# A change to a kernel

A Trainium2 kernel in raw Bass. Each change is traced through the code before it is run; then its result is given, and at the end why.

## The inputs

From the reference program:

~~~python
kernel_name = 'mk_xattn_ffn_d2_seqx_r4_1d46a8'
~~~

The reference program's inputs, by name, type and shape:

~~~text
x: float32 [2, 1024, 256]
ctx_1024: float32 [2, 77, 256]
fside_1x1xSxS2_0: float32 [1, 1, 1024, 77]
mask_BxSxS2_if1: int32 [2, 1024, 77]
L0_xattn_Wq: float32 [256, 256]
L0_xattn_Wk: float32 [256, 256]
L0_xattn_Wv: float32 [256, 256]
L0_xattn_Wo: float32 [256, 256]
L0_ffn_router_w: float32 [32, 256]
L0_ffn_router_bias: float32 [32]
L0_ffn_gate_w: float32 [32, 128, 256]
L0_ffn_up_w: float32 [32, 128, 256]
L0_ffn_down_w: float32 [32, 256, 128]
L0_ffn_sgate_w: float32 [512, 256]
L0_ffn_sup_w: float32 [512, 256]
L0_ffn_sdown_w: float32 [256, 512]
L1_xattn_Wq: float32 [256, 256]
L1_xattn_bq: float32 [256]
L1_xattn_Wk: float32 [256, 256]
L1_xattn_bk: float32 [256]
L1_xattn_Wv: float32 [256, 256]
L1_xattn_bv: float32 [256]
L1_xattn_Wo: float32 [256, 256]
L1_xattn_bo: float32 [256]
L1_ffn_gate_w: float32 [8, 256]
L1_ffn_gate_b: float32 [8]
L1_ffn_expert_bias: float32 [8]
L1_ffn_w1: float32 [8, 256, 1024]
L1_ffn_b1: float32 [8, 1024]
L1_ffn_w2: float32 [8, 1024, 256]
L1_ffn_b2: float32 [8, 256]
~~~

## The kernel

This version passes the check below. Parts that the changes do not touch are left out, as marked.

~~~python
from contextlib import ExitStack
import concourse.bass as bass
import numpy as np
from concourse import mybir
F32 = mybir.dt.float32
BF16 = mybir.dt.bfloat16
I32 = mybir.dt.int32
U32 = mybir.dt.uint32
ALU = mybir.AluOpType
ACT = mybir.ActivationFunctionType
AX = mybir.AxisListType
P = 128
B, S, D = 2, 1024, 256
S2 = 77
N = B * S
NT = N // P
# ... lines 17 to 21 left out
H, DH = 16, 16
HG = 4
NG = H // HG
PC = (H * S2 + P - 1) // P
LASTROWS = H * S2 - (PC - 1) * P
VC = DH + 1
E0, TOPK, F0 = 32, 4, 128
FS = 512
# ... lines 30 to 34 left out
TILES0 = (N * TOPK - E0) // P + E0
# ... lines 36 to 41 left out
HEAD0 = [P * c // S2 for c in range(PC)]
# ... lines 43 to 48 stand in the diff
def need(eng, sem, n):
    if not isinstance(n, int) or n > 0:
# ... lines 51 to 53 left out
def turns(tiles, v, n=4):
    return (tiles - v + n - 1) // n
def build(nc, A):
    ctx = ExitStack()
    with ctx:
        def sb(name, shape, dt=F32):
            return ctx.enter_context(nc.sbuf_tensor(name, shape, dt))
        def sem(name):
            return ctx.enter_context(nc.semaphore(name))
        def cut(region, at, shape, dt=F32):
            n = int(np.prod(shape))
            words = n if dt in (F32, I32, U32) else (n + 1) // 2
            v = region[:, at:at + words]
            if dt != F32:
                v = v.bitcast(dt)
            if len(shape) > 1:
                names = "abcd"[:len(shape)]
                v = v.rearrange(f"p ({' '.join(names)}) -> p {' '.join(names)}",
                                **dict(zip(names, shape)))
            return v, at + words
        v_rows = [nc.dram_tensor(f"v_rows{l}", (B, H * S2, DH), F32).ap() for l in range(2)]
        xn_d = [nc.dram_tensor(f"normed{l}", (N, D), F32).ap() for l in range(2)]
# ... lines 76 to 78 left out
        R2 = sb("R2", [P, E1 * FC1 * D])
        X = sb("X", [P, NT * D])
        U = sb("U", [P, UW])
        gu_w, _ = cut(R1, 0, (KC, E0, 2 * F0))
# ... lines 83 to 87 left out
        sgu_w, o = cut(R2, o, (KC, 2 * FS))
        sdown_w, o = cut(R2, o, (FS // P, D))
# ... lines 90 to 92 left out
        kbd, vbd, bias = [None, None], [None, None], [None, None]
        kbd[0], o = cut(R2, o, (B * KC, HG, S2))
        vbd[0], o = cut(R2, o, (B * PC, 3 * VC))
        bias[0], o = cut(R2, o, (TB, S2))
        assert o <= E1 * FC1 * D
        w2_w, _ = cut(R2, 0, (E1, FC1, D))
        x, _ = cut(X, 0, (NT, D))
# ... lines 100 to 104 left out
        bias[1], o = cut(U, o, (NT, S2))
        temp_at = o
# ... lines 107 to 110 left out
        yg, _ = cut(R1, 2 * KC * F1, (NYG * TOPK, D))
# ... lines 112 to 138 left out
        b2_b, _ = cut(R1, 2 * KC * F1 + NYG * TOPK * D, (E1, D))
# ... lines 140 to 150 left out
        hs = [None, None]
        o = temp_at
        hs[0], o = cut(U, o, (FS,))
        hs[1], o = cut(U, o, (FS,))
        th, o = cut(U, o, (FS,))
        hsT, o = cut(U, o, (FS // P, P))
# ... lines 157 to 175 left out
        ident = sb("ident", [P, P])
        tri = sb("tri", [P, P], BF16)
        ones16 = sb("ones16", [P, P], BF16)
        iota = sb("iota", [P, P])
        iota_e = iota[:, 0:E0]
        iota16 = sb("iota16", [P, P], BF16)
# ... lines 182 to 194 left out
        xT = sb("xT", [P, KC, P])
        xrT = sb("xrT", [P, KC, P])
# ... lines 197 to 206 left out
        m8 = [sb(f"m8_{i}", [P, 8]) for i in range(2)]
# ... lines 208 to 216 stand in the diff
        for i in range(4):
            if i == 3:
                at = o
            v, at = cut(R2, at, (TOPK, P), BF16)
            oh_row.append(v)
            v, at = cut(R2, at, (TOPK, 2, PLAN0), BF16)
            oh_tile.append(v)
        o = at
        tile_i, o = cut(R2, o, (NT * TOPK,), I32)
        row_i, o = cut(R2, o, (NT * TOPK,), I32)
# ... lines 227 to 236 stand in the diff
        er, o = cut(U, o, (NT,))
        rk = sb("rk", [P, NT * TOPK])[:, :]
# ... lines 239 to 242 left out
        idx_all = sb("idx_all", [P, PLAN0], I32)
# ... lines 244 to 249 left out
        plan_e = sb("plan_e", [1, PLAN0], I32)
        y0 += [xr[0][:, :], xr[1][:, :]]
# ... lines 252 to 258 stand in the diff
        phases = [0]
        def phase_barrier(eng, k):
            eng.drain().then_inc(phase_end, 1)
            eng.wait_ge(phase_end, 5 * k)
# ... lines 263 to 271 left out
        bias_in = [sem("bias0_in"), sem("bias1_in")]
# ... lines 273 to 288 left out
        AT, ATL = Sems("at"), [Sems(f"at{l}", gath=NYG) for l in range(2)]
        RT, RTL = Sems("rt", saved=2), [Sems("rt0"), Sems("rt1")]
        R0, R1S = RTL
        SH = Sems("sh", rows=4, gu_mm=2)
        EX = [Sems("ex0", gath=NXG, out=4), Sems("ex1", gath=4, gath3=2, out=4)]
        block = ctx.enter_context(nc.Block())
        place = [0]
# ... lines 296 to 307 left out
        def par(j, n=2):
            return (place[0] + j) % n
        def attention_steps(step, last=NT + 2):
# ... lines 311 to 325 stand in the diff
            steps(eng, step, -5, E1, PLAN1 - 8, TILES1 - 1, 4)
        def load_expert(eng, regs, i, v, ne):
            if isinstance(i, int) and i < E1 and ne == E1:
# ... lines 329 to 339 left out
        def on(t, j, tiles=NT):
            return not isinstance(t, int) or 0 <= t + j < tiles
# ... lines 342 to 358 left out
        def _(sp):
# ... lines 360 to 373 left out
            sp.dma_start(sgu_w, A["sgu"]).then_inc(shared_in, 16)
            sp.dma_start(sdown_w, A["sdown"]).then_inc(shared_in, 16)
            for name in ("Wk", "Wv", "Wq", "Wo"):
                sp.dma_start(attn_w[1][name], A[f"L1_{name}"]).then_inc(attn_in[1], 16)
# ... lines 378 to 384 stand in the diff
                e = bass.ds(k * EP, EP)
                save_rows(sp, 0, 2 * k, 0)
                sp.dma_start(gu_w[:, :, e, :], A["gu"][:, :, e, :]).then_inc(experts0_in, 16)
# ... lines 388 to 399 left out
            sp.dma_start(down_w[:, E0 - EP:, :], A["down"][:, E0 - EP:, :]).then_inc(experts0_in, 16)
            sp.wait_ge(RT["xt_mm"], NT)
            for u in range(2):
# ... lines 403 to 411 stand in the diff
                sp.wait_ge(EX[0]["y"], i + 1)
                sp.dma_start(y_d[bass.ds(i * P, P), :], y0[par(0, 4)]).then_inc(EX[0]["out"][par(0, 4)], 16)
# ... lines 414 to 420 stand in the diff
                             x[:, bass.ds(t, 1), :].rearrange("p a n -> p (a n)")).then_inc(RTL[1]["x_saved"], 16)
# ... lines 422 to 427 stand in the diff
                            sp.wait_ge(AT[(None, "q_mm", "pv_mm", "ot_mm")[g]], NT + t + (None, 5, 3, 3)[g])
                        if t < 2:
                            e = 4 * t + g
                            sp.dma_start(b2_b[:, e], A["b2"][:, e].partition_broadcast(P)).then_inc(b12_in, 16)
# ... lines 432 to 438 left out
            def first_weights(i):
                if on(i, 0, TILES1):
# ... lines 441 to 443 left out
                    need(sp, EX[1]["h_mm"], 2 * (i - 1))
# ... lines 445 to 451 stand in the diff
            tri_f = chosen[:, 0:2 * P // E0, :].rearrange("p t e -> p (t e)").bitcast(F32)
            pool.dma_start(tri_f, A["tri"]).then_inc(tri_in, 16)
            pool.wait_ge(tri_in, 16)
            nc.gpsimd.tensor_copy(tri[:, :], tri_f)
            def attention(l):
                T, TL = AT, ATL[l]
                def step(t):
# ... lines 459 to 493 left out
            pool.wait_ge(R0["idx_all"], 1)
            for i in range(TILES0):
# ... lines 496 to 502 stand in the diff
                pool.wait_ge(RT["saved"][u], 16 * NT)
            pool.wait_ge(R1S["x_saved"], 16 * NT)
            pool.wait_ge(R0["idx_all"], 2)
# ... lines 506 to 508 left out
            def rows(i):
# ... lines 510 to 518 left out
            for s in range(-4, TILES1):
# ... lines 520 to 523 left out
                if on(s, 0, TILES1):
# ... lines 525 to 531 stand in the diff
            act.wait_ge(kv_w_in, 32)
            act.dma_start(x[:, FIRST:, :], A["x"][:, FIRST:, :]).then_inc(x_rest_in, 16)
# ... lines 534 to 540 left out
            def attention(l):
# ... lines 542 to 557 left out
                def step(t):
# ... lines 559 to 562 left out
                    if on(t, 2):
# ... lines 564 to 569 stand in the diff
                        ins = exps(t, n, 0)
# ... lines 571 to 595 left out
                    if on(t, 0):
                        act.wait_ge(T["ot_mm"], n + 1)
                        act.activation(oT[:, :, :].rearrange("p c n -> p (c n)"), bank[7][:, 0:D],
                                       ACT.Copy).then_inc(T["ot"], 1)
# ... lines 600 to 608 stand in the diff
                T, n = AT, 2 * NT - 1
                act.wait_ge(T["pt_mm"], 3 * n + 2)
                act.activation(pT[:, 4:8, :].rearrange("p c n -> p (c n)"), bank[6][:, :], ACT.Copy).then_inc(T["pt"], 1)
# ... lines 612 to 615 left out
                act.activation(oT[:, :, :].rearrange("p c n -> p (c n)"), bank[7][:, 0:D], ACT.Copy).then_inc(T["ot"], 1)
                for m in (n, n + 1):
# ... lines 618 to 638 stand in the diff
                if on(s, 3, TILES0):
                    act.wait_ge(X0["xt_mm"], s + 4)
# ... lines 641 to 645 left out
                if on(s, 2, TILES0):
                    act.wait_ge(X0["h_mm"], s + 3)
                    need(act, X0["h"], s + 1)
                    act.activation(th0[u], bank[2 + u][:, 0:F0], ACT.Silu).then_inc(X0["th"], 1)
# ... lines 650 to 656 stand in the diff
            act.activation(list1, bank[0][:, 0:P], ACT.Copy).then_inc(R1S["listed"], 1)
            X1 = EX[1]
            def experts1(s):
# ... lines 660 to 666 left out
                if on(s, 1, TILES1):
# ... lines 668 to 670 left out
                    for c in range(FC1 // 2):
                        ins = act.activation(hT1[v][:, c, :], bank[1 + 2 * v][:, c * P:(c + 1) * P], ACT.Relu,
# ... lines 673 to 679 stand in the diff
        def _(pe):
            def keep_busy(n, b=7):
                for _ in range(n):
                    pe.matmul(bank[b][:, :], ones16[:, :], ones16[:, 0:1].to_broadcast([P, 512]), start=True, stop=True)
# ... lines 684 to 686 left out
            def kv_v_mm(l):
                K, W = KV, attn_w[l]
                if l == 0:
                    pe.wait_ge(kv_w_in, 32)
                else:
                    pe.wait_ge(attn_in[1], 16 * 6)
                for b in range(B):
                    for c in range(KC):
                        mm = pe.matmul(kv_v[l][b], ctxT[:, c, b * S2:(b + 1) * S2], W["Wv"][:, c, :],
                                       start=(c == 0), stop=(c == KC - 1))
                    mm.then_inc(K["v_mm"], 1)
            def kv_k_mm(l):
                K, W = KV, attn_w[l]
                if l == 1:
                    pe.wait_ge(K["v_sb"], 2 * B)
                for m in range(KC):
                    for c in range(KC):
                        mm = pe.matmul(kv_k[l][m], W["Wk"][:, c, m * P:(m + 1) * P], ctxT[:, c, :],
                                       start=(c == 0), stop=(c == KC - 1))
                    mm.then_inc(K["k_mm"], 1)
# ... lines 707 to 709 left out
            def attention(l):
# ... lines 711 to 748 left out
                def weigh(t, n):
# ... lines 750 to 752 left out
                    for c in range(PC):
                        if c in (0, 4, 8):
                            pe.wait_ge(T["pt"], 3 * n + c // 4 + 1)
                        rows = P if c < PC - 1 else LASTROWS
# ... lines 757 to 782 left out
                def step0(t):
# ... lines 784 to 804 left out
                    if on(t, 2):
                        if t == -2:
                            pe.wait_ge(KV["v_sb"], B)
                            pe.wait_ge(KV["k_bd"], B * KC)
# ... lines 809 to 815 stand in the diff
# ... lines 816 to 821 left out
# ... lines 822 to 828 stand in the diff
                    n, u = t + NT, par(0)
                    TL = ATL[1]
# ... lines 831 to 833 left out
                    if on(t, 2):
# ... lines 835 to 840 stand in the diff
                        pe.wait_ge(T["ot"], n)
                    if on(t, -3):
                        pe.wait_ge(TL["chosen"], t - 2)
# ... lines 844 to 866 left out
                    if on(t, -1):
                        pe.wait_ge(RT["xn"], n)
                        if on(t, 2):
# ... lines 870 to 877 stand in the diff
                def turned(c, dst):
                    rows = min(P, H * S2 - c * P)
                    return pe.transpose(dst[0:rows, :], sc[u][:, c * P:c * P + rows], ident[:, :])
                def pv(c):
                    rows = P if c < PC - 1 else LASTROWS
# ... lines 883 to 963 left out
            def ranks():
                dst = bank[7][:, :].rearrange("p (t e) -> p t e", t=NT)
                pe.wait_ge(RT["planned"], 1)
                pe.matmul(dst, tri[:, :], chosen[:, :, :], start=True, stop=True, skip_group_check=True)
                for t in range(NT - 1):
                    mm = pe.matmul(dst[:, t + 1:, :], ones16[:, :],
                                   chosen[:, t:t + 1, :].to_broadcast([P, NT - 1 - t, E0]),
# ... lines 971 to 977 stand in the diff
                                   stop=(t == NT - 1))
# ... lines 979 to 985 stand in the diff
# ... lines 986 to 1003 left out
            def pick_rows1():
# ... lines 1005 to 1067 stand in the diff
            pe_experts = [pe.alloc_register(f"pe_expert{i}") for i in range(8)]
            def experts0(s):
# ... lines 1070 to 1091 left out
                if on(s, 0, TILES0):
# ... lines 1093 to 1095 left out
                    pe.matmul(bank[6 + u][:, 0:D], hT0[u], down_w[:, bass.ds(e, 1), :].rearrange("p a n -> p (a n)"),
                              start=True, stop=True).then_inc(X0["dn_mm"], 1)
                if on(s, 5, PLAN0) and (s + 5) % 4 == 0 or s == -3:
# ... lines 1099 to 1113 stand in the diff
            X1 = EX[1]
            pe.wait_ge(w2_in, 16 * 4 * E1)
            def experts1(s):
# ... lines 1117 to 1137 left out
                if on(s, 0, TILES1):
# ... lines 1139 to 1142 left out
                    for c in range(FC1):
                        if c == 0:
                            pe.wait_ge(X1["h"], s + 1)
                        if c == FC1 // 2:
                            pe.wait_ge(X1["ht"], s + 1)
                        mm = pe.matmul(bank[6 + u][:, 0:D], hT1[u][:, c, :],
                                       w2_w[:, bass.ds(e, 1), c, :].rearrange("p a n -> p (a n)"),
# ... lines 1150 to 1156 stand in the diff
                return (t + j) % TB
# ... lines 1158 to 1170 left out
            def values_of_ctx1():
                K = KV
                dve.memset(vf, 0.0).then_inc(K["vf_zero"], 1)
                dve.wait_ge(attn_in[1], 16 * 6)
                dve.tensor_scalar(bq4[:, :], bqk[:, 0, :], DH ** -0.5, None, ALU.mult).then_inc(K["bq"], 1)
                for b in range(B):
                    dve.wait_ge(K["v_mm"], 2 * B)
                    dve.tensor_tensor(v_sb[0:S2, b, :], kv_v[1][b], bv_b[0:S2, :], ALU.add).then_inc(K["v_sb"], 1)
            def keys(l):
                K = KV
                dve.wait_ge(consts_in, 16 * CONSTS)
                for m in range(KC):
                    dve.wait_ge(K["k_mm"], 2 * KC if l else m + 1)
                    if m:
                        dve.wait_ge(K["k_bd"], B * (KC * l + m))
                    dve.tensor_scalar(k_sb, kv_k[l][m], bqk[:, 1, m:m + 1] if l else 0.0, None,
                                      ALU.add).then_inc(K["k_sb"], 1)
                    dve.wait_ge(K["k_sb"], KC * l + m + 1)
                    for b in range(B):
                        dve.tensor_tensor(kbd[l][:, b * KC + m],
                                          k_sb[:, b * S2:(b + 1) * S2].unsqueeze(1).to_broadcast([P, HG, S2]),
                                          mask_k[:, :].unsqueeze(2).to_broadcast([P, HG, S2]),
                                          ALU.mult).then_inc(K["k_bd"], 1)
            def values(l, lo, hi):
                K = KV
                dve.wait_ge(K["v_back"], 16 * 2 * B * (l + 1))
                for i in range(lo, hi):
                    c = i % PC
                    v4 = vbd[l][:, i, :].rearrange("p (j d) -> p j d", j=3)
                    dve.tensor_tensor(v4[:, :, 0:DH], vf[:, i:i + 1, :].to_broadcast([P, 3, DH]),
# ... lines 1201 to 1206 stand in the diff
                    dve.wait_ge(x_in, 16)
                if l == 1:
                    dve.wait_ge(bias_in[1], 16)
# ... lines 1210 to 1236 left out
                def step(t):
                    n = t + NT * l
                    ne, nk = (E0, E1)[l], (TOPK, 1)[l]
# ... lines 1240 to 1245 stand in the diff
                        values(0, 0, PC)
                    if l == 0 and isinstance(t, int) and t == 1:
# ... lines 1248 to 1253 left out
                        dve.tensor_tensor(ohr1, bank[7][:, RK1:RK1 + E1], oh1[par(-3)], ALU.mult).then_inc(TL["ohr"], 1)
# ... lines 1255 to 1293 left out
                    if l == 1 and on(t, -3):
                        dve.wait_ge(TL["rank"], t - 2)
                        dve.scalar_tensor_tensor(out=slot[:, bass.ds(t - 3, 1)], in0=ef[:, bass.ds(t - 3, 1)],
                                                 scalar=float(N), in1=rk[:, 0:1], op0=ALU.mult,
                                                 op1=ALU.add).then_inc(TL["slot"], 1)
# ... lines 1299 to 1304 stand in the diff
                                          ALU.is_equal).then_inc(TL["chosen"], 1)
# ... lines 1306 to 1353 left out
                    elif l == 1 and on(t, 4):
# ... lines 1355 to 1363 stand in the diff
                T, TL, n = AT, ATL[1], 2 * NT - 1
# ... lines 1365 to 1369 left out
                    dve.tensor_tensor(ohr1, bank[b][:, RK:RK + E1], oh1[k % 2], ALU.mult).then_inc(TL["ohr"], 1)
# ... lines 1371 to 1385 left out
                    dve.tensor_copy(ef[:, k:k + 1], i8[k % 2][:, 0:1]).then_inc(RT["ef"], 1)
# ... lines 1387 to 1486 left out
                dve.tensor_tensor(first1, first1, own_e, ALU.mult).then_inc(plan, 1)
                dve.wait_ge(plan, 2)
# ... lines 1489 to 1508 stand in the diff
                dve.wait_ge(planned, m + 1)
# ... lines 1510 to 1517 left out
            def plan0():
                planned = RT["planned"]
                dve.wait_ge(RT["c_mm"], 1)
                tile_counts(E0, bank[7][:, 0:E0], 0)
                dve.tensor_tensor(later[:, :], part_id[:, :].to_broadcast([P, E0]), end[:, :],
                                  ALU.is_ge).then_inc(planned, 1)
                dve.wait_ge(planned, 5)
                dve.tensor_reduce(past, later[:, :], AX.X, ALU.add).then_inc(planned, 1)
                dve.tensor_tensor(first_tile[:, :], end[:, :], cntf[:, :], ALU.subtract).then_inc(R0["chain"], 1)
                dve.wait_ge(planned, 6)
# ... lines 1528 to 1553 stand in the diff
                dve.wait_ge(R0["split"], 2)
                need(dve, R0["placed_mm"], t - 3)
                for j in range(TOPK):
                    a = t * TOPK + j
                    dve.tensor_scalar(oh_row[t % 4][:, j, :], iota16[:, :], row_f[:, a:a + 1], None, ALU.is_equal)
                    dve.tensor_scalar(oh_tile[t % 4][:, j, 0, :], iota16[:, 0:PLAN0], tile_f[:, a:a + 1],
                                      part_id[:, 0:1], ALU.is_equal, ALU.mult)
                    ins = dve.tensor_scalar(oh_tile[t % 4][:, j, 1, :], iota16[:, 0:PLAN0], tile_f[:, a:a + 1],
                                            float(P * t), ALU.is_equal, ALU.mult)
                ins.then_inc(R0["one_hot"], 1)
# ... lines 1564 to 1570 stand in the diff
                split = R0["split"]
                dve.wait_ge(ATL[1]["slot"], hi)
                dve.tensor_scalar(hi_i[:, lo:hi], slot[:, lo:hi], P.bit_length() - 1, None,
# ... lines 1574 to 1604 left out
            def weights():
                w3 = wgt[:, :].rearrange("p (t j) -> p t j", t=NT)
                dve.wait_ge(RTL[0]["exp"], 1)
                dve.tensor_reduce(es, w3, AX.X, ALU.add).then_inc(RTL[0]["weighing"], 1)
                dve.wait_ge(RTL[0]["weighing"], 1)
# ... lines 1610 to 1649 stand in the diff
                if isinstance(s, int) and s == 0:
                    dve.wait_ge(bias_in[1], 16)
                    dve.tensor_scalar(bias[1], bias[1].bitcast(I32), 0.0, MASKED, ALU.is_equal,
# ... lines 1653 to 1655 left out
                if on(s, 2, TILES0):
                    dve.wait_ge(X0["th"], s + 3)
                    dve.tensor_tensor(h0[u], th0[u], bank[2 + u][:, F0:2 * F0], ALU.mult).then_inc(X0["h"], 1)
                if on(s, 0, TILES0):
                    dve.wait_ge(X0["dn_mm"], s + 1)
# ... lines 1661 to 1667 stand in the diff
            rows1()
            X1 = EX[1]
# ... lines 1670 to 1672 left out
            def experts1(s):
# ... lines 1674 to 1688 left out
                if on(s, 0, TILES1):
# ... lines 1690 to 1692 left out
                    dve.tensor_tensor(y1[u], bank[6 + u][:, 0:D], b2_b[:, bass.ds(e, 1), :].rearrange("p a n -> p (a n)"),
                                      ALU.add).then_inc(X1["y"], 1)
                    dve.wait_ge(X1["y"], s + 1)
# ... lines 1696 to 1702 stand in the diff
    return {
        "ident": np.eye(P, dtype=np.float32),
# ... lines 1705 to 1709 left out
        "iota": np.tile(np.arange(P, dtype=np.float32), (P, 1)),
# ... lines 1711 to 1752 left out
~~~

## The check

Each version is built for the chip and then run in the instruction-level simulator with its race detector on. The run must end, and the outputs must be finite and agree with the reference within bounds. A version can fail by a data race, a semaphore race, a deadlock, NaN or inf, wrong values, a read of memory that it has not written, or a refusal by the build. The simulator fills memory that was never written with NaN and refuses most reads of bytes that still belong to an earlier tile.

## Change 1, to the kernel above

~~~diff
--- before.py
+++ after.py
@@ -43,6 +43,7 @@
 UW = 11600
 NXG = 6
 NYG = 4
+ND = 12
 NOH = NT
 TEMP_END = 9276
 VF_BACK = 632
@@ -208,9 +209,8 @@
         i8 = [sb(f"i8_{i}", [P, 8], U32) for i in range(2)]
         ef = sb("ef", [P, NT * TOPK])
         at_r2 = E0 * D + KC * 2 * FS + FS // P * D
-        oh, o = cut(R2, at_r2, (NT * TOPK, E0), BF16)
-        ohr, o = cut(R2, o, (NT * TOPK, E0))
-        pair, _ = cut(R2, o - NT * TOPK * E0, (2, NT, E0))
+        oh, _ = cut(U, temp_at - NT * S2, (NT * TOPK, E0), BF16)
+        ohr, o = cut(R2, at_r2, (NT * TOPK, E0))
         place_of, o = cut(R2, o, (NT, E0))
         oh_row, oh_tile = [], []
         at = o - NT * E0 - NT * TOPK * E0
@@ -227,10 +227,21 @@
         tile_f, o = cut(R2, o, (NT * TOPK,))
         row_f, o = cut(R2, o, (NT * TOPK,))
         assert o <= E1 * FC1 * D
+        o = at_r2
+        hsd = [None, None]
+        hsd[0], o = cut(R2, o, (FS,))
+        hsd[1], o = cut(R2, o, (FS,))
+        thd, o = cut(R2, o, (FS,))
+        hsTd, o = cut(R2, o, (FS // P, P))
+        rows_d = []
+        for i in range(NT - ND):
+            v, o = cut(R2, o, (D,))
+            rows_d.append(v)
         last16 = UW - 2 * E1
         oh1 = [cut(U, last16 + i * E1 // 2, (E1,), BF16)[0] for i in range(2)]
         ohr1 = cut(U, last16 + E1, (E1,))[0]
         chosen = sb("chosen", [P, NT, E0], BF16)
+        pairs = sb("pairs", [P, 2, 2, E0], BF16)
         before1 = chosen[:, :, :].rearrange("p t e -> p (t e)")
         o = temp_at + 4 * FS
         es, o = cut(U, o, (NT,))
@@ -252,7 +263,7 @@
         xg1 += [xn[0][:, :], xn[1][:, :]]
         rows_in = [xn[0][:, :], xn[1][:, :], xr[0][:, :], xr[1][:, :]]
         bank = [ctx.enter_context(nc.psum_tensor(f"bank{i}", [P, 512], F32)) for i in range(8)]
-        rows_T = [(bank[6], bank[5])[t] if t < 2 else bank[4] for t in range(NT)]
+        rows_T = [(bank[6], bank[5])[t] if t < 2 else bank[4] if t < ND else bank[7] for t in range(NT)]
         kv_v = [[bank[2 + b][0:S2, 0:D] for b in range(B)], [bank[7][0:S2, b * D:(b + 1) * D] for b in range(B)]]
         kv_k = [[bank[m][:, 0:B * S2] for m in range(KC)], [bank[7][:, m * B * S2:(m + 1) * B * S2] for m in range(KC)]]
         phase_end = sem("phase_end")
@@ -311,15 +322,14 @@
             for t in range(-5, last + 1):
                 place[0] = t % 2
                 step(t)
+        LATE = {-5: (ND - 2, ND - 1, ND), -3: (ND + 1,), -2: (ND + 2,)}
         def rows_asked(t):
             if t < -5:
                 return 0
             ahead = TOPK * (t + 6) if t < -1 else TOPK * 4 + (TOPK + 1) * (t + 2)
             return min(NT * TOPK, ahead, TOPK * (t + NYG + 4))
-        def shared_steps(step, first, last):
-            for t in range(first, last + 1):
-                place[0] = t % 4
-                step(t)
+        def has(t, lo, hi):
+            return lo <= t < hi
         def experts0_steps(eng, step):
             steps(eng, step, -6, 4, PLAN0 - 8, TILES0 - 1, 4)
         def experts1_steps(eng, step):
@@ -378,7 +388,6 @@
             sp.dma_start(b1T[:, :, :], A["b1"]).then_inc(b12_in, 16)
             sp.dma_start(bqk[:, :, :], A["bqk"]).then_inc(attn_in[1], 16)
             sp.dma_start(bv_b[0:S2, :], A["bv"].partition_broadcast(S2)).then_inc(attn_in[1], 16)
-            sp.dma_start(bias[1].bitcast(I32), A["mask1"]).then_inc(bias_in[1], 16)
             sp.dma_start(rw[1][:, :, :], A["rw1"]).then_inc(route_in[1], 16)
             sp.dma_start(rb[1][:, :, :], A["rb1"].partition_broadcast(P)).then_inc(route_in[1], 16)
             with sp.Fori(0, NT // 2 - 1) as k:
@@ -403,9 +412,13 @@
                 sp.wait_ge(RT["saved"][u], 16 * NT // 2)
             shared_rows(2)
             shared_rows(3)
-            for t in range(4, NT):
+            for t in range(4, ND):
                 sp.wait_ge(SH["xt_mm"], t - 3)
                 shared_rows(t)
+            sp.wait_ge(R0["idx_all"], 1)
+            sp.dma_start(bias[1].bitcast(I32), A["mask1"]).then_inc(bias_in[1], 16)
+            for t in range(ND, NT):
+                sp.dma_start(rows_d[t - ND], xn_d[0][t * P:(t + 1) * P, :]).then_inc(SH["rows"][t % 4], 16)
             kv_values(sp, 1)
             sp.dma_start(bo_b, A["bo"].partition_broadcast(P)).then_inc(bo_in, 16)
             def store(i):
@@ -414,7 +427,6 @@
             steps(sp, store, 0, 0, PLAN0 - 4, TILES0 - 1, 4)
             for u in range(4):
                 sp.wait_ge(EX[0]["out"][u], 16 * turns(TILES0, u))
-            phase_barrier(sp, 1)
             def save_x3(t):
                 sp.wait_ge(AT["x"], NT + t + 1)
                 sp.dma_start(x3_d[bass.ds(t * P, P), :],
@@ -422,6 +434,8 @@
             for t in range(NT):
                 save_rows(sp, 1, t, t % 2)
                 save_x3(t)
+                if t == 2:
+                    sp.wait_ge(SH["x"], NT)
                 if t < E1 + 4:
                     for g in range(4):
                         if g:
@@ -445,7 +459,7 @@
                     sp.dma_start(w1_of[par(0)], A["w1"][:, :, bass.ds(e, 1), :].rearrange(
                         "p c a f -> p c (a f)")).then_inc(w1_in[par(0)], 16)
             steps(sp, first_weights, 2, E1 + 4, PLAN1 - 4, TILES1 - 1, 4)
-            phase_barrier(sp, 2)
+            phase_barrier(sp, 1)
         @block.gpsimd
         def _(pool):
             pool.memset(ones16[:, :], 1.0).then_inc(ones_set, 1)
@@ -496,7 +510,8 @@
                 need(pool, EX[0]["xt_mm"], i - NXG + 1)
                 pool.indirect_dma_start(xg0[i % NXG], None, xn_d[0], bass.IndirectOffsetOnAxis(idx_all[:, i:i + 1], 0)
                                         ).then_inc(EX[0]["gath"][i % NXG], 16)
-            phase_barrier(pool, 1)
+            for u in range(4):
+                pool.wait_ge(EX[0]["out"][u], 16 * turns(TILES0, u))
             attention(1)
             X1, last_row = EX[1], pool.snap(N - 1)
             for u in range(2):
@@ -525,7 +540,7 @@
                     results(s)
             for v in range(4):
                 pool.wait_ge(X1["out"][v], 16 * turns(TILES1, v))
-            phase_barrier(pool, 2)
+            phase_barrier(pool, 1)
         @block.scalar
         def _(act):
             act.dma_start(x[:, 0:FIRST, :], A["x"][:, 0:FIRST, :]).then_inc(x_in, 16)
@@ -564,6 +579,8 @@
                         act.wait_ge(T["xt_mm"], n + 3)
                         act.activation(xT[:, :, :].rearrange("p c n -> p (c n)"), bank[4][:, 0:D],
                                        ACT.Copy).then_inc(T["xt"], 1)
+                    if l == 1 and t == -2:
+                        shared(NT - 1, ND, NT)
                     if on(t, 0):
                         transposed(n, 1)
                     if l == 1 and on(t, 1):
@@ -600,9 +617,12 @@
                     if l == 1 and on(t, -1):
                         rows_to_route(n)
                 def step_and_shared(t):
-                    if l == 0 and isinstance(t, int) and t == NT:
-                        shared_steps(shared, -2, -1)
-                        place[0] = t % 2
+                    if l == 0 and t == NT:
+                        shared(-2, 0, ND)
+                        shared(-1, 0, ND)
+                    if l == 1 and t in LATE:
+                        for a in LATE[t]:
+                            shared(a, ND, NT)
                     step(t)
                 attention_steps(step_and_shared, (NT + 2, NT - 2)[l])
             def last_tile1():
@@ -618,21 +638,23 @@
                     act.wait_ge(RT["xt_mm"], m)
                     act.activation(xrT[:, :, :].rearrange("p c n -> p (c n)"), bank[4][:, 0:D],
                                    ACT.Copy).then_inc(RT["xt"], 1)
-            def shared(t):
-                if on(t, 1):
+            def shared(t, lo, hi):
+                th_, hsT_, xT_ = (th, hsT, xT) if lo == 0 else (thd, hsTd, xrT)
+                if has(t + 1, lo, hi):
                     act.wait_ge(SH["gu_mm"][0], t + 2)
                     need(act, SH["h"], t + 1)
-                    act.activation(th, bank[2 * par(1)][:, :], ACT.Silu).then_inc(SH["th"], 1)
-                if on(t, 0):
+                    act.activation(th_, bank[2 * ((t + 1) % 2)][:, :], ACT.Silu).then_inc(SH["th"], 1)
+                if has(t, lo, hi):
                     act.wait_ge(SH["ht_mm"], t + 1)
                     need(act, SH["dn_mm"], t)
-                    act.activation(hsT.rearrange("p c n -> p (c n)"), bank[5][:, :], ACT.Copy).then_inc(SH["ht"], 1)
-                if on(t, 2):
+                    act.activation(hsT_.rearrange("p c n -> p (c n)"), bank[5][:, :], ACT.Copy).then_inc(SH["ht"], 1)
+                if has(t + 2, lo, hi):
                     act.wait_ge(SH["xt_mm"], t + 3)
-                    act.activation(xT[:, :, :].rearrange("p c n -> p (c n)"), rows_T[t + 2][:, 0:D],
+                    act.activation(xT_[:, :, :].rearrange("p c n -> p (c n)"), rows_T[t + 2][:, 0:D],
                                    ACT.Copy).then_inc(SH["xt"], 1)
             attention(0)
-            shared_steps(shared, 0, NT - 1)
+            for t in range(ND):
+                shared(t, 0, ND)
             X0 = EX[0]
             def experts0(s):
                 u = par(0)
@@ -650,7 +672,6 @@
             experts0_steps(act, experts0)
             act.wait_ge(RT["below"], NT)
             act.activation(wgt[:, :], wgt[:, :], ACT.Exp).then_inc(R0["exp"], 1)
-            phase_barrier(act, 1)
             attention(1)
             last_tile1()
             act.wait_ge(R0["placed_mm"], 2 * NT)
@@ -673,7 +694,7 @@
                                              bias=b1_of[v][:, c:c + 1])
                     ins.then_inc(X1["h"], 1)
             experts1_steps(act, experts1)
-            phase_barrier(act, 2)
+            phase_barrier(act, 1)
         def batch(t, j):
             return (t + j) // TB
         @block.tensor
@@ -809,7 +830,7 @@
                         scores(t, n)
                     if on(t, -1):
                         if t == NT:
-                            shared(-1)
+                            shared(-1, 0, ND)
                         if t == NT - 1:
                             pe.wait_ge(T["copied"], 2 * NT)
                             keep_busy(4, 0)
@@ -822,7 +843,7 @@
                     if t == -1:
                         keep_busy(6)
                     if t == NT - 1:
-                        shared(-2)
+                        shared(-2, 0, ND)
                     if on(t, 0):
                         output_turned(n)
                 def step1(t):
@@ -835,6 +856,8 @@
                         if on(t, -2):
                             pe.wait_ge(RT["xt"], n - 1)
                         rows_turned(n, par(2))
+                    if t == -2:
+                        shared(NT - 1, ND, NT)
                     if on(t, 0):
                         transpose_p(n, u, 1)
                     if on(t, -1):
@@ -870,8 +893,13 @@
                             pe.wait_ge(T["q"], n + 3)
                         route_turned(par(-1))
                 step = (step0, step1)[l]
+                def step_and_shared(t):
+                    if l == 1 and t in LATE:
+                        for a in LATE[t]:
+                            shared(a, ND, NT)
+                    step(t)
                 pe.wait_ge(route_in[l], 32)
-                attention_steps(step, (NT + 2, NT - 2)[l])
+                attention_steps(step_and_shared, (NT + 2, NT - 2)[l])
             def last_tile1():
                 T, TL, W, n = AT, ATL[1], attn_w[1], 2 * NT - 1
                 u = (NT - 1) % 2
@@ -971,7 +999,7 @@
                                    start=False, stop=True, skip_group_check=True)
                 mm.then_inc(R0["rk_mm"], 1)
             def counts0():
-                pe.wait_ge(R0["chosen"], 1)
+                pe.wait_ge(R0["chosen"], NT)
                 pe.wait_ge(AT["x"], NT)
                 for t in range(NT):
                     mm = pe.matmul(bank[7][:, 0:E0], ones16[:, :], chosen[:, t, :], start=(t == 0),
@@ -979,7 +1007,7 @@
                 mm.then_inc(RT["c_mm"], 1)
             def plan_experts0():
                 pe.wait_ge(RT["planned"], 7)
-                pe.wait_ge(R0["chain"], 5)
+                pe.wait_ge(R0["chain"], 2)
                 pe.transpose(bank[7][0:1, 0:PLAN0], tile_e[0:PLAN0, :], ident[0:PLAN0, 0:PLAN0]).then_inc(
                     RT["turned"], 1)
             def rows_of_tiles(t):
@@ -1005,63 +1033,66 @@
                 pe.wait_ge(R1S["listed"], 1)
                 pe.wait_ge(R1S["pick"], 1)
                 pe.matmul(bank[7][:, P:P + PLAN1], list1, pick1, start=True, stop=True).then_inc(R1S["picked"], 1)
-            def shared(t):
+            def shared(t, lo, hi):
                 u = t % 2
                 v = 1 - u
+                late = lo == ND
+                xT_, hs_, hsT_ = (xrT, hsd, hsTd) if late else (xT, hs, hsT)
                 if t == -2:
                     pe.wait_ge(shared_in, 32)
                 def hidden(a):
                     for c in range(KC):
-                        mm = pe.matmul(bank[2 * v + a][:, :], xT[:, c, :], sgu_w[:, c, a * FS:(a + 1) * FS],
+                        mm = pe.matmul(bank[2 * v + a][:, :], xT_[:, c, :], sgu_w[:, c, a * FS:(a + 1) * FS],
                                        start=(c == 0), stop=(c == KC - 1))
                     mm.then_inc(SH["gu_mm"][a], 1)
-                if on(t, 1):
+                if has(t + 1, lo, hi):
                     pe.wait_ge(SH["xt"], t + 2)
                     need(pe, SH["h"], t)
                     hidden(0)
-                if t == 2:
-                    counts0()
-                if t == 3:
-                    ranks()
-                if t == 4:
-                    plan_experts0()
-                if t == NT - 2:
-                    pe.wait_ge(R0["idx_all"], 1)
-                    kv_v_mm(1)
-                if t == NT - 1:
-                    kv_k_mm(1)
-                if on(t, 0):
+                if not late:
+                    if t == 0:
+                        counts0()
+                    if t == 1:
+                        ranks()
+                    if t == 2:
+                        plan_experts0()
+                    if t == ND - 2:
+                        pe.wait_ge(R0["idx_all"], 1)
+                        kv_v_mm(1)
+                    if t == ND - 1:
+                        kv_k_mm(1)
+                if has(t, lo, hi):
                     pe.wait_ge(SH["h"], t + 1)
                     need(pe, SH["ht"], t)
                     for c in range(FS // P):
-                        mm = pe.transpose(bank[5][:, c * P:(c + 1) * P], hs[u][:, c * P:(c + 1) * P], ident[:, :])
+                        mm = pe.transpose(bank[5][:, c * P:(c + 1) * P], hs_[u][:, c * P:(c + 1) * P], ident[:, :])
                     mm.then_inc(SH["ht_mm"], 1)
-                if on(t, 1):
+                if has(t + 1, lo, hi):
                     hidden(1)
-                if t == 6:
+                if t == 3:
                     rows_of_tiles(0)
-                if 6 <= t < 14:
-                    for a in range(2 * t - 11, min(NT, 2 * t - 9)):
+                if 4 <= t < 9:
+                    for a in range(3 * t - 11, 3 * t - 8):
                         rows_of_tiles(a)
-                if on(t, 2):
+                if has(t + 2, lo, hi):
                     pe.wait_ge(SH["rows"][(t + 2) % 4], landed(t + 2, 4))
                     need(pe, SH["xt"], t + 2)
                     if t == 0:
                         pe.wait_ge(RT["lg"], NT)
+                    src = rows_d[t + 2 - ND] if late else rows_in[(t + 2) % 4]
                     for c in range(KC):
-                        mm = pe.transpose(rows_T[t + 2][:, c * P:(c + 1) * P],
-                                          rows_in[(t + 2) % 4][:, c * P:(c + 1) * P], ident[:, :])
+                        mm = pe.transpose(rows_T[t + 2][:, c * P:(c + 1) * P], src[:, c * P:(c + 1) * P], ident[:, :])
                     mm.then_inc(SH["xt_mm"], 1)
-                if on(t, 0):
+                if has(t, lo, hi):
                     pe.wait_ge(SH["ht"], t + 1)
                     need(pe, SH["x"], t)
                     for c in range(FS // P):
-                        mm = pe.matmul(bank[6][:, 0:D], hsT[:, c, :], sdown_w[:, c, :], start=(c == 0),
+                        mm = pe.matmul(bank[6][:, 0:D], hsT_[:, c, :], sdown_w[:, c, :], start=(c == 0),
                                        stop=(c == FS // P - 1))
                     mm.then_inc(SH["dn_mm"], 1)
             attention(0)
-            for t in range(NT - 1):
-                shared(t)
+            for t in range(ND - 1):
+                shared(t, 0, ND)
             X0 = EX[0]
             pe.wait_ge(experts0_in, 16 * NT)
             pe.wait_ge(R0["plan_e"], 1)
@@ -1099,15 +1130,13 @@
                     first = 0 if s == -3 else s + 5
                     pe.reg_load(pe_experts[first % 8:first % 8 + 4], plan_e[0:1, first:first + 4])
             experts0(-3)
-            shared(NT - 1)
+            shared(ND - 1, 0, ND)
             for s in range(-2, TILES0):
                 if s == 0:
-                    pe.wait_ge(SH["x"], NT)
+                    pe.wait_ge(SH["x"], ND)
                     pe.wait_ge(KV["k_sb"], 2 * KC)
                 experts0(s)
-            phase_barrier(pe, 1)
-            pe.wait_ge(ATL[1]["gath"][0], 16 * TOPK)
-            keep_busy(18)
+            pe.wait_ge(X0["y"], TILES0)
             attention(1)
             last_tile1()
             keep_busy(16, 6)
@@ -1150,7 +1179,7 @@
                                        start=(c == 0), stop=(c == FC1 - 1))
                     mm.then_inc(X1["dn_mm"], 1)
             experts1_steps(pe, experts1)
-            phase_barrier(pe, 2)
+            phase_barrier(pe, 1)
         @block.vector
         def _(dve):
             def tile_in_batch(t, j):
@@ -1201,6 +1230,17 @@
                                       mask_v[:, c, :].unsqueeze(2).to_broadcast([P, 3, DH]), ALU.mult)
                     dve.tensor_copy(v4[:, :, DH:DH + 1], mask_v[:, c, :].unsqueeze(2)).then_inc(K["v_bd"], 1)
             dve.memset(vf, 0.0).then_inc(KV["vf_zero"], 1)
+            oh4 = oh.rearrange("p (t j) e -> p t j e", t=NT)
+            def chosen0(k):
+                two = pairs[:, k % 2]
+                dve.wait_ge(RT["ef"], k + 1)
+                dve.tensor_tensor(oh4[:, k], iota_e.unsqueeze(1).to_broadcast([P, TOPK, E0]),
+                                  ef[:, k * TOPK:(k + 1) * TOPK].unsqueeze(2).to_broadcast([P, TOPK, E0]),
+                                  ALU.is_equal).then_inc(R0["choice"], 1)
+                dve.wait_ge(R0["choice"], 2 * k + 1)
+                dve.tensor_tensor(two, oh4[:, k, 0:2, :], oh4[:, k, 2:4, :], ALU.add).then_inc(R0["choice"], 1)
+                dve.wait_ge(R0["choice"], 2 * k + 2)
+                dve.tensor_tensor(chosen[:, k, :], two[:, 0], two[:, 1], ALU.add).then_inc(R0["chosen"], 1)
             def attention(l):
                 T, TL = AT, ATL[l]
                 if l == 0:
@@ -1240,6 +1280,7 @@
                     w, m = par(-2), n - 1
                     if l == 0 and isinstance(t, int) and t == -2:
                         keys(0)
+                        dve.tensor_copy(iota16[:, :], iota[:, :])
                         dve.wait_ge(bias_in[0], 32)
                         dve.wait_ge(route_in[0], 32)
                     if l == 0 and isinstance(t, int) and t == -1:
@@ -1299,6 +1340,8 @@
                     if on(t, -2):
                         dve.wait_ge(RT["ix"], m)
                         dve.tensor_copy(ef[:, bass.ds((t - 2) * nk, nk)], i8[w][:, 0:nk]).then_inc(RT["ef"], 1)
+                    if l == 0 and on(t, -3):
+                        chosen0(t - 3)
                     if l == 1 and on(t, -2):
                         dve.wait_ge(RT["ef"], m)
                         dve.tensor_tensor(oh1[w], iota_e[:, 0:E1], ef[:, bass.ds(t - 2, 1)].to_broadcast([P, E1]),
@@ -1355,9 +1398,13 @@
                         for j in range(2):
                             combine(t + 4, j)
                 def step_and_shared(t):
-                    if l == 0 and isinstance(t, int) and t == NT + 1:
-                        shared_steps(shared_step, -1, -1)
-                        place[0] = t % 2
+                    if l == 0 and t == NT + 1:
+                        shared_step(-1, 0, ND)
+                    if l == 1 and t in LATE:
+                        for a in LATE[t]:
+                            shared_step(a, ND, NT)
+                    if l == 1 and t == -1:
+                        shared_step(NT - 1, ND, NT)
                     step(t)
                 attention_steps(step_and_shared, (NT + 2, NT - 2)[l])
             def last_tile1():
@@ -1489,20 +1536,6 @@
                 dve.tensor_reduce(own_first1, first1, AX.X, ALU.add).then_inc(plan, 1)
                 dve.wait_ge(plan, 3)
                 dve.tensor_scalar(pick1, tile_less, own_first1, None, ALU.is_equal).then_inc(R1S["pick"], 1)
-            oh4 = oh.rearrange("p (t j) e -> p t j e", t=NT)
-            def choices():
-                k_all = NT * TOPK
-                dve.tensor_copy(iota16[:, :], iota[:, :])
-                dve.wait_ge(RT["ef"], NT)
-                dve.tensor_tensor(oh, iota_e.unsqueeze(1).to_broadcast([P, k_all, E0]),
-                                  ef[:, :].unsqueeze(2).to_broadcast([P, k_all, E0]),
-                                  ALU.is_equal).then_inc(R0["chain"], 1)
-                dve.wait_ge(R0["chain"], 1)
-                for a in range(2):
-                    dve.tensor_tensor(pair[:, a], oh4[:, :, 2 * a, :], oh4[:, :, 2 * a + 1, :],
-                                      ALU.add).then_inc(R0["chain"], 1)
-                dve.wait_ge(R0["chain"], 3)
-                dve.tensor_tensor(chosen[:, :, :], pair[:, 0], pair[:, 1], ALU.add).then_inc(R0["chosen"], 1)
             def tile_counts(ne, counted, m):
                 planned = RT["planned"]
                 dve.tensor_scalar(cnt[:, 0:ne], counted, float(P - 1), None, ALU.add).then_inc(planned, 1)
@@ -1528,26 +1561,26 @@
                 dve.tensor_scalar(tile_e[:, :], past, float(E0 - 1), None, ALU.min).then_inc(planned, 1)
             def places0():
                 dve.wait_ge(R0["rk_mm"], 1)
-                dve.wait_ge(R0["chain"], 4)
+                dve.wait_ge(R0["chain"], 1)
                 dve.scalar_tensor_tensor(out=place_of, in0=first_tile[:, :].unsqueeze(1).to_broadcast([P, NT, E0]),
                                          scalar=float(P), in1=bank[7][:, :].rearrange("p (t e) -> p t e", t=NT),
                                          op0=ALU.mult, op1=ALU.add).then_inc(R0["chain"], 1)
-                dve.wait_ge(R0["chain"], 5)
+                dve.wait_ge(R0["chain"], 2)
                 dve.tensor_tensor(ohr.rearrange("p (t j) e -> p t j e", t=NT),
                                   place_of.unsqueeze(2).to_broadcast([P, NT, TOPK, E0]), oh4,
                                   ALU.mult).then_inc(R0["chain"], 1)
             def slots0():
                 dve.wait_ge(RT["turned"], 1)
                 dve.tensor_copy(plan_e[:, 0:PLAN0], bank[7][0:1, 0:PLAN0]).then_inc(R0["plan_e"], 1)
-                dve.wait_ge(R0["chain"], 6)
+                dve.wait_ge(R0["chain"], 3)
                 dve.tensor_reduce(rk, ohr, AX.X, ALU.add).then_inc(R0["chain"], 1)
-                dve.wait_ge(R0["chain"], 7)
+                dve.wait_ge(R0["chain"], 4)
                 dve.tensor_copy(slot[:, :], rk).then_inc(R0["chain"], 1)
-                dve.wait_ge(R0["chain"], 8)
+                dve.wait_ge(R0["chain"], 5)
                 dve.tensor_scalar(tile_i, slot[:, :], P.bit_length() - 1, None,
                                   ALU.logical_shift_right).then_inc(R0["chain"], 1)
                 dve.tensor_scalar(row_i, slot[:, :], P - 1, None, ALU.bitwise_and).then_inc(R0["chain"], 1)
-                dve.wait_ge(R0["chain"], 10)
+                dve.wait_ge(R0["chain"], 7)
                 dve.tensor_copy(tile_f, tile_i).then_inc(R0["split"], 1)
                 dve.tensor_copy(row_f, row_i).then_inc(R0["split"], 1)
             def tiles_of(t):
@@ -1564,7 +1597,7 @@
             def rows0():
                 dve.wait_ge(R0["placed_mm"], NT)
                 dve.tensor_copy(idx_tens[:, :], bank[7][:, PLAN0:2 * PLAN0]).then_inc(R0["chain"], 1)
-                dve.wait_ge(R0["chain"], 11)
+                dve.wait_ge(R0["chain"], 8)
                 dve.tensor_tensor(idx_all[:, :], bank[7][:, 0:PLAN0], idx_tens[:, :], ALU.add).then_inc(
                     R0["idx_all"], 1)
             def split1(lo, hi, m):
@@ -1610,40 +1643,45 @@
                 dve.reciprocal(er, es).then_inc(RTL[0]["weighing"], 1)
                 dve.wait_ge(RTL[0]["weighing"], 2)
                 dve.tensor_tensor(w3, w3, er.unsqueeze(2).to_broadcast([P, NT, TOPK]), ALU.mult)
-            def shared(t):
-                if on(t, 0):
+            def shared(t, lo, hi):
+                if has(t, lo, hi):
                     dve.wait_ge(SH["dn_mm"], t + 1)
                     xt_ = x[:, bass.ds(t, 1), :].rearrange("p a n -> p (a n)")
                     dve.tensor_tensor(xt_, bank[6][:, 0:D], xt_, ALU.add).then_inc(SH["x"], 1)
-            def shared_hidden(t):
-                u = par(1)
-                if on(t, 1):
+            def shared_hidden(t, lo, hi):
+                u = (t + 1) % 2
+                hs_, th_ = (hsd, thd) if lo == ND else (hs, th)
+                if has(t + 1, lo, hi):
                     dve.wait_ge(SH["th"], t + 2)
                     dve.wait_ge(SH["gu_mm"][1], t + 2)
-                    dve.tensor_tensor(hs[u], th, bank[2 * u + 1][:, :], ALU.mult).then_inc(SH["h"], 1)
-            def shared_step(t):
-                shared_hidden(t)
-                if t == 2:
-                    plan0()
-                if t == 3:
-                    places0()
-                if t == 4:
-                    slots0()
-                if 5 <= t < 13:
-                    tiles_of(2 * t - 9)
-                if t == 13:
-                    rows0()
-                shared(t)
-                if t == 0:
-                    choices()
-                if 4 <= t < 12:
-                    tiles_of(2 * t - 8)
-                if t == NT - 2:
-                    values_of_ctx1()
-                if t == NT - 1:
-                    keys(1)
+                    dve.tensor_tensor(hs_[u], th_, bank[2 * u + 1][:, :], ALU.mult).then_inc(SH["h"], 1)
+            def shared_step(t, lo, hi):
+                shared_hidden(t, lo, hi)
+                if lo == 0:
+                    if t == 0:
+                        plan0()
+                    if t == 1:
+                        places0()
+                    if t == 2:
+                        slots0()
+                    if 3 <= t < 8:
+                        tiles_of(3 * t - 8)
+                    if t == 8:
+                        rows0()
+                shared(t, lo, hi)
+                if lo == 0:
+                    if t == 2:
+                        tiles_of(0)
+                    if 3 <= t < 8:
+                        tiles_of(3 * t - 7)
+                        tiles_of(3 * t - 6)
+                    if t == ND - 2:
+                        values_of_ctx1()
+                    if t == ND - 1:
+                        keys(1)
             attention(0)
-            shared_steps(shared_step, 0, NT - 1)
+            for t in range(ND):
+                shared_step(t, 0, ND)
             X0 = EX[0]
             def experts0(s):
                 u = par(0)
@@ -1661,7 +1699,6 @@
                     need(dve, X0["out"][par(0, 4)], 16 * (s // 4))
                     dve.tensor_copy(y0[par(0, 4)], bank[6 + u][:, 0:D]).then_inc(X0["y"], 1)
             experts0_steps(dve, experts0)
-            phase_barrier(dve, 1)
             weights()
             attention(1)
             last_tile1()
@@ -1696,7 +1733,7 @@
                     dve.wait_ge(X1["gath3"][u], landed(s, 2))
                     dve.tensor_tensor(y1[u], y1[u], x3g[u], ALU.add).then_inc(X1["y2"], 1)
             experts1_steps(dve, experts1)
-            phase_barrier(dve, 2)
+            phase_barrier(dve, 1)
 def constants():
     p = np.arange(P)
     f = P * np.arange(PC)[None, :] + p[:, None]
~~~

### Trace

1. Hunks in order.
- `ND = 12` is added. `oh` moves from R2 to U at `temp_at - NT*S2`, and `pair` goes. `hsd`, `thd`, `hsTd` and `rows_d` are cut at `at_r2`; `pairs` is new.
- `rows_T` uses bank 4 for tiles 2..11 and bank 7 for 12..15. `LATE` and `has` replace `shared_steps`.
- sp: the mask1 load moves behind `idx_all`. The rows loop stops at ND and four loads into `rows_d` follow. Barrier 1 goes, and `SH["x"] >= NT` is awaited at t == 2.
- pool: barrier 1 becomes waits on `EX[0]["out"]`.
- act: shared tiles 12..15 run inside attention(1), through `thd`, `hsTd` and `xrT`.
- pe: the same split, `counts0` waits `chosen` NT, the chain wait falls from 5 to 2, and barrier 1 becomes `X0["y"] >= TILES0`.
- dve: `chosen0(k)` per tile replaces `choices`, the chain counts shrink, and the planning steps move earlier.

2. Space. `oh` takes 16*4*32/2 = 1024 words, inside the 16*77 = 1232 words of `bias[1]`. `hsd`, `thd` and `hsTd` take 2048 words from `at_r2`, and `rows_d` takes 4*256, ending at +3072. `ohr` is 2048 and `place_of` 512; the fourth one-hot pair starts at +2560. With TILES0 = 8160//128 + 32 = 95, `rows_d` overlaps the one-hot buffers. No new name outgrows the old R2 layout.

3. Can the mask land over `oh` while it is read? `oh4` is last read by `places0`, which DVE runs at t = 1. sp issues mask1 after `sp.wait_ge(R0["idx_all"], 1)`, produced by `rows0` at t = 8 behind the chain waits. The one-hot readers finish too, since `rows0` waits `R0["placed_mm"], NT`. That line also frees the bytes of `rows_d`.

4. Chain counts: first_tile 1, place_of 2, ohr 3, rk 4, slot 5, tile_i and row_i 7, idx_tens 8. The waits 1, 2, 3, 4, 5, 7 and 8 match. `plan_experts0` needs the ranks in bank 7 read, and chain 2 is incremented by the instruction that reads them.

5. Does the earlier planning deadlock? `chosen0(15)` runs at DVE step 18 = NT+2. PE waits for it in `counts0` at shared(0), after hidden(0). DVE meets shared_step(-1) at NT+1, which needs only PE shared(-1) and ACT. `ranks` at t = 1 waits planned 1, given in `plan0` at DVE t = 0 before `shared(0)`. Turned, slots and tiles_of(0) follow at t = 2. No cycle appears.

6. One-hot trips. DVE: tile 0 at t = 2; 1, 2, 3 at t = 3; 4, 5, 6 at t = 4; 13, 14, 15 at t = 7. PE: 0 at t = 3; 1..3 at t = 4; 13..15 at t = 8. tiles_of(7) at DVE t = 5 needs placed_mm 4, which is row 4 at PE t = 5, whose one-hot came at DVE t = 4. `rows0` at DVE t = 8 needs 16, reached in PE shared(8). All four slots are reused behind `need(dve, R0["placed_mm"], t - 3)`.

7. `chosen` is also the staging space of `tri_f`, and its first write moves up to DVE step 3. Pool copies `tri` out before its attention loop. Which pool increment DVE meets before step 3 stands in left-out lines, so nothing is concluded.

8. Late pipeline. a = 10: transpose of tile 12 into bank 7, need `xt` 12, which the early loop supplies. a = 11: hidden of tile 12 into banks 0 and 1, DVE writes `hsd[0]`. a = 14: tile 15 in banks 2 and 3. a = 15: bank 5 and bank 6, with DVE adding at step -1. `xrT` is last read by hidden(1) at a = 14, before any `rows_to_route`. Bank 7's earlier readers are covered by `KV["k_sb"], 2*KC` and `X0["y"], TILES0`. Whether a bank 6 write of attention(1) can precede DVE's last read lies in left-out lines.

9. Removed barrier. yg and b2_b lie over `gu_w`; pool and sp wait for all `EX[0]["out"]`, which come after every `y`, hence after the PE reads. `SH["x"] >= NT` at sp t == 2 needs only work whose rows sp has already issued. The position of the w2 loads is left out.

10. `SH["rows"]` has four semaphores, one per t % 4. Before, every load t waited `SH["xt_mm"] >= t - 3`, so tile t-4 on that semaphore had already been awaited and transposed. The late loop `for t in range(ND, NT): sp.dma_start(rows_d[t - ND], ...).then_inc(SH["rows"][t % 4], 16)` carries no such wait. Does `idx_all >= 1` stand in for it?

11. Tiles 12 and 13: PE awaited tiles 8 and 9 in shared(6) and shared(7), before the last `rows_of_tiles` in shared(8). `idx_all` needs placed_mm 16, so these are ordered.

12. Tile 14 uses rows[2], shared with tile 10. In PE shared(8) the code runs `for a in range(3*t - 11, 3*t - 8)`, rows 13..15, and only then `pe.wait_ge(SH["rows"][(t + 2) % 4], landed(t + 2, 4))` for tile 10. placed_mm 16 precedes that wait. DVE can raise `idx_all` through `rows0`, which stands before its `shared(8)`, while PE has not passed it.

13. Tile 15 uses rows[3] with tile 11. PE awaits tile 11 in shared(9). sp issues tile 11 after xt_mm 8, then waits `idx_all`, sends mask1 and issues tiles 12..15. With three loads per semaphore before the late one, rows[3] must reach 48 for tile 11 and 64 for tile 15. Nothing printed orders tile 15's increments after PE's wait at 48 or after tile 11's landing.

14. Could a common queue close this? The Trainium skill's DMA page says completion is not FIFO per issuing engine, and that two DMAs in flight on one semaphore can fill each other's count, so that a wait passes before the earlier data has fully landed. Both loads are in flight here, so the 48 can be a mixture of tile 11's and tile 15's increments. Separate destinations do not help, because the shared count is what PE trusts before reading `rows_in[3]`. The finding stands.

15. Weighing. Planning order, chain counts, one-hot reuse and the mask overlay close. Bank 6 at the seam and the `tri_f` staging stay open in hidden lines, and both would come later or are speculative. The unordered increments on rows[2] and rows[3] follow from printed lines and occur in the first phase. The forecast is a semaphore race on `SH["rows"]`.

Verdict before the run: it fails with a semaphore race (chance of passing: 17 in 100).

### Result

The version failed with a semaphore race.

~~~text
SemaphoreRace: SP (I-165) increments semaphore 132:sh_rows2 from 48 to 64 and is not ordered after PE (I-4301)'s wait for it >= 48, which can be met by SP (I-158) (incremented it to 48) and also by this update: on hardware the wait may pass after either.
~~~

## Trying a fix

Steps 10 and 12 found it: the message's update from 48 to 64 on sh_rows2 is tile 14's load, and the wait for 48 is PE's for tile 10. `idx_all` does not order them. Every late load needs the early loop's wait, tile 15 included.

~~~diff
--- before.py
+++ after.py
@@ -419,4 +419,5 @@
             sp.dma_start(bias[1].bitcast(I32), A["mask1"]).then_inc(bias_in[1], 16)
             for t in range(ND, NT):
+                sp.wait_ge(SH["xt_mm"], t - 3)
                 sp.dma_start(rows_d[t - ND], xn_d[0][t * P:(t + 1) * P, :]).then_inc(SH["rows"][t % 4], 16)
             kv_values(sp, 1)
~~~

Counts 9 to 12 of `SH["xt_mm"]` follow PE's waits for tiles 8 to 11, so each fourth increment is ordered after the wait at 48. PE reaches count 12 in `shared(9)`, before it needs anything that sp issues after these loads, so no deadlock should arise. No space or semaphore total changes. The remaining risk is a hidden second fault, such as bank 6 or 7 at the start of `attention(1)`, or `tri_f` in `chosen`; it weighs noticeably. Chance of passing: 63 in 100.

The patched version passed the check.

The run confirms the cause and the ordering that the wait supplies; the patched version was not run on a chip. The patch cures the fault. The cause's "Every late load needs the early loop's wait" is false: for tiles 12 and 13 `idx_all` already orders the loads, as step 11 shows. Given up is issuing tiles 14 and 15 before PE has transposed tiles 10 and 11. The same line covers tile 15.

## Why change 1 failed

The rule is that an increment which a wait for a count does not count is safe when it is ordered after that wait, or after the increments that the wait counted. The message states the race that is left when it is ordered after neither. Before the change, `sp.wait_ge(SH["xt_mm"], t - 3)` gave every load from tile 4 on the first of these orders.

On a chip, the Trainium skill's page on DMA says completion is not FIFO per issuing engine and that two DMAs in flight on one semaphore can fill each other's count. PE could then read part of `rows_in[2]` stale if tile 10 were still landing. Harm is possible by rule, likely rare; not run.

The trace in hindsight. The forecast was right, and step 12 decided it; steps 10 and 14 gave the missing wait and the rule. Step 13's case on rows[3] is the same fault one semaphore on, and the repair's wait covers it.

Step 6 is false in "placed_mm 4, which is row 4 at PE t = 5, whose one-hot came at DVE t = 4". With one increment per row, `placed_mm` 4 is row 3, at PE t = 4, its one-hot at DVE t = 3; the absence of a cycle holds.

Steps 7, 8 and 9 left doubts to left-out lines. The patched version passes, so the simulator finds no fault there; that settles nothing about the chip.

To carry over. When a load loop is split and one part loses its per-trip wait, check for each semaphore of the ring that the replacement wait orders the new increment after the consumer's wait on the previous count, or after the increments which that wait counted, and not merely after nearby work on the same engine.
